# Second-layer attention: the masked per-head key tile is built on the scalar engine instead of the vector engine

A Trainium2 kernel in raw Bass, reviewed for correctness before it was run.

## The reference

~~~python
import numpy as np
import jax
import jax.numpy as jnp
def _softmax(x, axis=-1):
    return jax.nn.softmax(x, axis=axis)
def _gelu(x):
    return jax.nn.gelu(x, approximate=True)
def _silu(x):
    return jax.nn.silu(x)
def _sigmoid(x):
    return jax.nn.sigmoid(x)
def _layernorm(x, axis=-1, eps=1e-05):
    m = jnp.mean(x, axis=axis, keepdims=True)
    v = jnp.var(x, axis=axis, keepdims=True)
    return (x - m) / jnp.sqrt(v + eps)
def _scatter_add(tgt, idx, src, axis=0):
    return tgt.at[idx].add(src)
def _segment_sum(src, seg, n):
    return jax.ops.segment_sum(src, seg, n)
kernel_name = 'mk_flamingo_gated_d2_seqx_r8_1a248c'
def setup_inputs(seed: int=0):
    np.random.seed(seed)
    _w = jnp.asarray
    def _rec_inputs():
        import jax
        import jax.numpy as jnp
        _rk = jax.random.key(seed)
        x = -0.0003929 + 0.9999 * jax.random.normal(jax.random.fold_in(_rk, 1), (64, 128, 128), jnp.float32)
        _lenS = 128 - jax.random.randint(jax.random.fold_in(_rk, 7), (64,), 0, max(1, 128 // 4) + 1, jnp.int32)
        _lenS2 = 77 - jax.random.randint(jax.random.fold_in(_rk, 8), (64,), 0, max(1, 77 // 4) + 1, jnp.int32)
        _ctx_1024P = jax.random.normal(jax.random.fold_in(_rk, 11), (64, 16, 128), jnp.float32)
        _ctx_1024c = jax.random.dirichlet(jax.random.fold_in(_rk, 511), 0.3 * jnp.ones((16,), jnp.float32), (64, 77))
        _ctx_1024t = jnp.einsum('bsk,bkd->bsd', _ctx_1024c, _ctx_1024P)
        _ctx_1024t = _ctx_1024t * jax.lax.rsqrt(jnp.mean(jnp.square(_ctx_1024t)) + 1e-12) * 0.953939
        ctx_1024 = 4.13588e-05 + 0.999923 * (_ctx_1024t + 0.3 * jax.random.normal(jax.random.fold_in(_rk, 611), (64, 77, 128), jnp.float32))
        _g = jax.random.normal(jax.random.fold_in(_rk, 9001), (2, 2), jnp.float32)
        _g = jnp.sign(_g) * jnp.maximum(jnp.abs(_g), 1.0) + (_g == 0) * 1.0
        g_xattn = _g[0]
        g_ffn = _g[1]
        return (x, ctx_1024, g_xattn, g_ffn)
    x, ctx_1024, g_xattn, g_ffn = _rec_inputs()
    def _L0_xattn_setup():
        import jax, jax.numpy as jnp
        import numpy as np
        DIM = 128
        HEADS = 8
        DIM_HEAD = 64
        INNER = HEADS * DIM_HEAD
        SCALE = DIM_HEAD ** (-0.5)
        EPS = 1e-05
        def _layernorm(x, gamma, beta):
            mu = jnp.mean(x, axis=-1, keepdims=True)
            var = jnp.var(x, axis=-1, keepdims=True)
            return (x - mu) * jax.lax.rsqrt(var + EPS) * gamma + beta
        key = jax.random.key(seed)
        ks = jax.random.split(key, 6)
        x = jax.random.normal(ks[0], (4, 512, DIM), dtype=jnp.float32)
        media = jax.random.normal(ks[1], (4, 256, DIM), dtype=jnp.float32)
        gamma = jnp.ones((DIM,), dtype=jnp.float32)
        beta = jnp.zeros((DIM,), dtype=jnp.float32)
        Wq = jax.random.normal(ks[2], (DIM, INNER), dtype=jnp.float32) * DIM ** (-0.5)
        Wkv = jax.random.normal(ks[3], (DIM, 2 * INNER), dtype=jnp.float32) * DIM ** (-0.5)
        Wout = jax.random.normal(ks[4], (INNER, DIM), dtype=jnp.float32) * INNER ** (-0.5)
        return {'x': x, 'media': media, 'gamma': gamma, 'beta': beta, 'Wq': Wq, 'Wkv': Wkv, 'Wout': Wout}
    _L0_xattn_all = _L0_xattn_setup()
    _L0_xattn_in = {k: v for k, v in _L0_xattn_all.items() if k in ('gamma', 'beta', 'Wq', 'Wkv', 'Wout')}
    del _L0_xattn_all
    def _L0_ffn_setup():
        import jax, jax.numpy as jnp
        import numpy as np
        D_MODEL, EXPERT_DIM, NUM_EXPERTS, TOP_K = (128, 256, 16, 2)
        SEQ_LEN, BATCH = (256, 2)
        key = jax.random.key(seed)
        ks = jax.random.split(key, 8)
        s_d = 1.0 / np.sqrt(D_MODEL)
        s_h = 1.0 / np.sqrt(EXPERT_DIM)
        return {'x': jax.random.normal(ks[0], (SEQ_LEN, BATCH, D_MODEL), jnp.float32), 'Wg': jax.random.uniform(ks[1], (D_MODEL, NUM_EXPERTS), jnp.float32, -s_d, s_d), 'bg': jax.random.uniform(ks[2], (NUM_EXPERTS,), jnp.float32, -s_d, s_d), 'bias': jnp.zeros((NUM_EXPERTS,), jnp.float32), 'W1': jax.random.uniform(ks[3], (NUM_EXPERTS, D_MODEL, EXPERT_DIM), jnp.float32, -s_d, s_d), 'b1': jax.random.uniform(ks[4], (NUM_EXPERTS, EXPERT_DIM), jnp.float32, -s_d, s_d), 'W2': jax.random.uniform(ks[5], (NUM_EXPERTS, EXPERT_DIM, D_MODEL), jnp.float32, -s_h, s_h), 'b2': jax.random.uniform(ks[6], (NUM_EXPERTS, D_MODEL), jnp.float32, -s_h, s_h)}
    _L0_ffn_all = _L0_ffn_setup()
    _L0_ffn_in = {k: v for k, v in _L0_ffn_all.items() if k in ('Wg', 'bg', 'bias', 'W1', 'b1', 'W2', 'b2')}
    del _L0_ffn_all
    def _L1_xattn_setup():
        import jax, jax.numpy as jnp
        import numpy as np
        D_MODEL = 128
        NUM_HEADS = 16
        D_K = D_MODEL // NUM_HEADS
        B, S = (4, 256)
        key = jax.random.key(seed)
        ks = jax.random.split(key, 11)
        scale = 1.0 / np.sqrt(D_MODEL)
        inp = {'query': jax.random.normal(ks[0], (B, S, D_MODEL), dtype=jnp.float32), 'key': jax.random.normal(ks[1], (B, S, D_MODEL), dtype=jnp.float32), 'value': jax.random.normal(ks[2], (B, S, D_MODEL), dtype=jnp.float32), 'Wq': jax.random.normal(ks[3], (D_MODEL, D_MODEL), dtype=jnp.float32) * scale, 'bq': jnp.zeros((D_MODEL,), dtype=jnp.float32), 'Wk': jax.random.normal(ks[4], (D_MODEL, D_MODEL), dtype=jnp.float32) * scale, 'bk': jnp.zeros((D_MODEL,), dtype=jnp.float32), 'Wv': jax.random.normal(ks[5], (D_MODEL, D_MODEL), dtype=jnp.float32) * scale, 'bv': jnp.zeros((D_MODEL,), dtype=jnp.float32), 'Wo': jax.random.normal(ks[6], (D_MODEL, D_MODEL), dtype=jnp.float32) * scale, 'bo': jnp.zeros((D_MODEL,), dtype=jnp.float32)}
        return inp
    _L1_xattn_all = _L1_xattn_setup()
    _L1_xattn_in = {k: v for k, v in _L1_xattn_all.items() if k in ('Wq', 'bq', 'Wk', 'bk', 'Wv', 'bv', 'Wo', 'bo')}
    del _L1_xattn_all
    def _L1_ffn_setup():
        import jax, jax.numpy as jnp
        import numpy as np
        FEATURES = 128
        D_IN = 128
        def fp8_gemm_optimized(x, input_scale, kernel, kernel_scale):
            s_in = input_scale[0]
            s_k = kernel_scale[0]
            x_q = (x.astype(jnp.float32) / s_in).astype(jnp.float8_e4m3fn)
            k_q = (kernel.astype(jnp.float32) / s_k).astype(jnp.float8_e4m3fn)
            y = jnp.dot(x_q.astype(jnp.float32), k_q.astype(jnp.float32), preferred_element_type=jnp.float32)
            return y * (s_in * s_k)
        key = jax.random.key(seed)
        kx, kk, kb = jax.random.split(key, 3)
        x = jax.random.normal(kx, (4, 1024, D_IN), dtype=jnp.float32)
        limit = np.sqrt(6.0 / (D_IN + FEATURES)).astype(np.float32)
        kernel = jax.random.uniform(kk, (D_IN, FEATURES), dtype=jnp.float32, minval=-limit, maxval=limit).astype(jnp.bfloat16)
        input_scale = jnp.ones((1,), dtype=jnp.float32)
        kernel_scale = jnp.ones((1,), dtype=jnp.float32)
        bias = jnp.zeros((FEATURES,), dtype=jnp.bfloat16)
        return {'x': x, 'kernel': kernel, 'input_scale': input_scale, 'kernel_scale': kernel_scale, 'bias': bias}
    _L1_ffn_all = _L1_ffn_setup()
    _L1_ffn_in = {k: v for k, v in _L1_ffn_all.items() if k in ('kernel', 'input_scale', 'kernel_scale', 'bias')}
    del _L1_ffn_all
    return {'x': x, 'ctx_1024': ctx_1024, 'g_xattn': g_xattn, 'g_ffn': g_ffn, 'L0_xattn_gamma': _L0_xattn_in['gamma'], 'L0_xattn_beta': _L0_xattn_in['beta'], 'L0_xattn_Wq': _L0_xattn_in['Wq'], 'L0_xattn_Wkv': _L0_xattn_in['Wkv'], 'L0_xattn_Wout': _L0_xattn_in['Wout'], 'L0_ffn_Wg': _L0_ffn_in['Wg'], 'L0_ffn_bg': _L0_ffn_in['bg'], 'L0_ffn_bias': _L0_ffn_in['bias'], 'L0_ffn_W1': _L0_ffn_in['W1'], 'L0_ffn_b1': _L0_ffn_in['b1'], 'L0_ffn_W2': _L0_ffn_in['W2'], 'L0_ffn_b2': _L0_ffn_in['b2'], 'L1_xattn_Wq': _L1_xattn_in['Wq'], 'L1_xattn_bq': _L1_xattn_in['bq'], 'L1_xattn_Wk': _L1_xattn_in['Wk'], 'L1_xattn_bk': _L1_xattn_in['bk'], 'L1_xattn_Wv': _L1_xattn_in['Wv'], 'L1_xattn_bv': _L1_xattn_in['bv'], 'L1_xattn_Wo': _L1_xattn_in['Wo'], 'L1_xattn_bo': _L1_xattn_in['bo'], 'L1_ffn_kernel': _L1_ffn_in['kernel'], 'L1_ffn_input_scale': _L1_ffn_in['input_scale'], 'L1_ffn_kernel_scale': _L1_ffn_in['kernel_scale'], 'L1_ffn_bias': _L1_ffn_in['bias']}
def reference(x, ctx_1024, g_xattn, g_ffn, L0_xattn_gamma, L0_xattn_beta, L0_xattn_Wq, L0_xattn_Wkv, L0_xattn_Wout, L0_ffn_Wg, L0_ffn_bg, L0_ffn_bias, L0_ffn_W1, L0_ffn_b1, L0_ffn_W2, L0_ffn_b2, L1_xattn_Wq, L1_xattn_bq, L1_xattn_Wk, L1_xattn_bk, L1_xattn_Wv, L1_xattn_bv, L1_xattn_Wo, L1_xattn_bo, L1_ffn_kernel, L1_ffn_input_scale, L1_ffn_kernel_scale, L1_ffn_bias):
    import jax
    import jax.numpy as jnp
    def _L0_xattn_ref(x, media, gamma, beta, Wq, Wkv, Wout):
        import jax, jax.numpy as jnp
        import numpy as np
        DIM = 128
        HEADS = 8
        DIM_HEAD = 64
        INNER = HEADS * DIM_HEAD
        SCALE = DIM_HEAD ** (-0.5)
        EPS = 1e-05
        def _layernorm(x, gamma, beta):
            mu = jnp.mean(x, axis=-1, keepdims=True)
            var = jnp.var(x, axis=-1, keepdims=True)
            return (x - mu) * jax.lax.rsqrt(var + EPS) * gamma + beta
        b, n, _ = x.shape
        j = media.shape[1]
        xn = _layernorm(x, gamma, beta)
        q = xn @ Wq
        kv = media @ Wkv
        k, v = jnp.split(kv, 2, axis=-1)
        q = q.reshape(b, n, HEADS, DIM_HEAD).transpose(0, 2, 1, 3) * SCALE
        k = k.reshape(b, j, HEADS, DIM_HEAD).transpose(0, 2, 1, 3)
        v = v.reshape(b, j, HEADS, DIM_HEAD).transpose(0, 2, 1, 3)
        sim = jnp.einsum('bhid,bhjd->bhij', q, k)
        sim = sim - jax.lax.stop_gradient(jnp.max(sim, axis=-1, keepdims=True))
        attn = jax.nn.softmax(sim, axis=-1)
        out = jnp.einsum('bhij,bhjd->bhid', attn, v)
        out = out.transpose(0, 2, 1, 3).reshape(b, n, INNER)
        return out @ Wout
    def _L0_ffn_ref(x, Wg, bg, bias, W1, b1, W2, b2):
        import jax, jax.numpy as jnp
        import numpy as np
        D_MODEL, EXPERT_DIM, NUM_EXPERTS, TOP_K = (128, 256, 16, 2)
        SEQ_LEN, BATCH = (256, 2)
        logits = jnp.einsum('sbd,de->sbe', x, Wg) + bg + bias
        vals, idx = jax.lax.top_k(logits, TOP_K)
        w = jax.nn.softmax(vals - jnp.max(vals, axis=-1, keepdims=True), axis=-1)
        cw = jnp.einsum('sbk,sbke->sbe', w, jax.nn.one_hot(idx, NUM_EXPERTS, dtype=x.dtype))
        h = jax.nn.relu(jnp.einsum('sbd,edh->esbh', x, W1) + b1[:, None, None, :])
        y = jnp.einsum('esbh,ehd->esbd', h, W2) + b2[:, None, None, :]
        out = jnp.einsum('esbd,sbe->sbd', y, cw)
        return out
    def _L1_xattn_ref(query, key, value, Wq, bq, Wk, bk, Wv, bv, Wo, bo):
        import jax, jax.numpy as jnp
        import numpy as np
        D_MODEL = 128
        NUM_HEADS = 16
        D_K = D_MODEL // NUM_HEADS
        B, S = (4, 256)
        b, sq, _ = query.shape
        sk = key.shape[1]
        Q = query @ Wq + bq
        K = key @ Wk + bk
        V = value @ Wv + bv
        Q = Q.reshape(b, sq, NUM_HEADS, D_K).transpose(0, 2, 1, 3)
        K = K.reshape(b, sk, NUM_HEADS, D_K).transpose(0, 2, 1, 3)
        V = V.reshape(b, sk, NUM_HEADS, D_K).transpose(0, 2, 1, 3)
        scores = jnp.einsum('bhqd,bhkd->bhqk', Q, K) / jnp.sqrt(jnp.float32(D_K))
        attn = jax.nn.softmax(scores, axis=-1)
        out = jnp.einsum('bhqk,bhkd->bhqd', attn, V)
        out = out.transpose(0, 2, 1, 3).reshape(b, sq, D_MODEL)
        return out @ Wo + bo
    def _L1_ffn_ref(x, kernel, input_scale, kernel_scale, bias):
        import jax, jax.numpy as jnp
        import numpy as np
        FEATURES = 128
        D_IN = 128
        def fp8_gemm_optimized(x, input_scale, kernel, kernel_scale):
            s_in = input_scale[0]
            s_k = kernel_scale[0]
            x_q = (x.astype(jnp.float32) / s_in).astype(jnp.float8_e4m3fn)
            k_q = (kernel.astype(jnp.float32) / s_k).astype(jnp.float8_e4m3fn)
            y = jnp.dot(x_q.astype(jnp.float32), k_q.astype(jnp.float32), preferred_element_type=jnp.float32)
            return y * (s_in * s_k)
        dtype = jnp.bfloat16
        x = x.astype(dtype)
        orig_shape = x.shape
        x2 = x.reshape(-1, x.shape[-1])
        y = fp8_gemm_optimized(x2, input_scale, kernel, kernel_scale)
        y = y.astype(dtype) + bias
        return y.reshape(orig_shape[:-1] + (FEATURES,))
    x = x + jnp.tanh(g_xattn[0]) * _L0_xattn_ref(_layernorm(x, axis=-1), ctx_1024, L0_xattn_gamma, L0_xattn_beta, L0_xattn_Wq, L0_xattn_Wkv, L0_xattn_Wout)
    x = x + jnp.tanh(g_ffn[0]) * _L0_ffn_ref(_layernorm(x, axis=-1), L0_ffn_Wg, L0_ffn_bg, L0_ffn_bias, L0_ffn_W1, L0_ffn_b1, L0_ffn_W2, L0_ffn_b2)
    x = x + jnp.tanh(g_xattn[1]) * _L1_xattn_ref(_layernorm(x, axis=-1), ctx_1024, ctx_1024, L1_xattn_Wq, L1_xattn_bq, L1_xattn_Wk, L1_xattn_bk, L1_xattn_Wv, L1_xattn_bv, L1_xattn_Wo, L1_xattn_bo)
    x = x + jnp.tanh(g_ffn[1]) * _L1_ffn_ref(_layernorm(x, axis=-1), L1_ffn_kernel, L1_ffn_input_scale, L1_ffn_kernel_scale, L1_ffn_bias)
    return x
_drawn_inputs = setup_inputs
def setup_inputs(seed=0):
    import zlib
    import numpy as np
    out = dict(_drawn_inputs(seed))
    spreads = {'g_ffn': (-1.0, 0.2),
     'L0_xattn_gamma': (1.0, 0.2),
     'L0_xattn_beta': (0.0, 0.297),
     'L0_ffn_bias': (0.0, 0.1),
     'L1_xattn_bq': (0.0, 0.333),
     'L1_xattn_bk': (0.0, 0.8),
     'L1_xattn_bv': (0.0, 0.1),
     'L1_xattn_bo': (0.0, 0.1),
     'L1_ffn_bias': (0.0, 0.1)}
    factors = {'L0_ffn_b1': 4.159, 'L0_ffn_b2': 2.741}
    for name, (base, spread) in spreads.items():
        noise = np.random.default_rng([zlib.crc32(name.encode()), seed]).standard_normal(out[name].shape)
        drawn = base * np.exp(spread * noise) if base else spread * noise
        out[name] = jnp.asarray(drawn.astype(out[name].dtype))
    for name, factor in factors.items():
        out[name] = (out[name] * factor).astype(out[name].dtype)
    return out
~~~

## The kernel before

This version passed the check below.

Parts that the change does not touch are left out, as marked.

~~~python
import concourse.bass as bass
from concourse import mybir
from contextlib import ExitStack
F32 = mybir.dt.float32
BF16 = mybir.dt.bfloat16
I32 = mybir.dt.int32
ALU = mybir.AluOpType
ACT = mybir.ActivationFunctionType
X = mybir.AxisListType.X
P = 128
class Step:
    def __init__(self, value, place, count, turn=None, per_turn=2, edge=True):
        self.value, self.place, self.count, self.turn, self.per_turn = value, place, count, turn, per_turn
        self.edge = edge and isinstance(value, int)
    def at(self, lag):
        if isinstance(self.value, int):
            b = self.value - lag
            return b if 0 <= b < self.count else None
        return self.value - lag
    def par(self, lag):
        return (self.place - lag) % 2
    def ring(self, lag, size):
        return (self.place - lag) % size
    def seen(self, lag, now=0):
        n = self.value - lag + now
        return min(max(n, 0), self.count) if isinstance(n, int) else n
# ... lines 27 to 39 left out
class Experts:
    def __init__(self, engine, table):
        self.engine, self.table, self.words = engine, table, {}
    def of(self, t, lag):
        if isinstance(t.value, int):
            word, k = divmod(t.at(lag), 4)
# ... lines 46 to 58 left out
def flamingo_two_layers(nc, a, out, xs_dram, ys_dram, J):
    NB, N, D = a["x"].shape
    CW = a["ctxA"].shape[2]
    H0 = 8
    DH0 = a["WqT"].shape[0]
    BODY, SLOT = P // 2, P // H0
    REST = J - BODY
# ... lines 66 to 68 left out
    NE, EH, _ = a["W2"].shape
    HQ = EH // P
    WS = EH + HQ
    EPS = 1e-5
    NCH = 2
    CB = NB // NCH
    NT = (2 * CB * N + NE * (P - 1)) // P
    GT = 4
    NT += -NT % (4 * GT)
    NG_B = NT // GT
    HB0 = H0 // 2
    SIDE = HB0 * J
    GH = 4
    NG = H1 // GH
    KEYS = P // GH
    NKB = -(-J // KEYS)
    KW = NKB * KEYS
    LAST_KEYS = J - (NKB - 1) * KEYS
    assert NKB == 3 and KW <= P and a["ctxC"].shape[2] == KW + KEYS
    SETUP_STEPS = 12
    ROUTE_STEPS = 19
    ROW_AT = 8
    BV_AT = 16
    TAIL = NKB * P
    LOOP0 = 16
    LAST_LAG_A, LAST_LAG_B, LAST_LAG_C = 6, 6, 16
    LOOPB = 32
    LEADC = LAST_LAG_C + 1
    TURN = 8
    PICK_LAG = 10
    EARLY = CB - CB // 4
    AHEAD = 4
    ONE_A_STEP = 26
    ROUTE0 = CB + LAST_LAG_A
    ROUTE0 += -ROUTE0 % TURN
    COUNT_AT = CB + PICK_LAG
    SCATTER_AT = COUNT_AT + 3
    SCATTER_STEPS = 25
    assert ROUTE0 <= COUNT_AT and SCATTER_AT < ROUTE0 + TURN
    ctx = ExitStack()
    with ctx:
        def sb(name, shape, dt=F32):
            return ctx.enter_context(nc.sbuf_tensor(name, shape, dt))
        def sem(name):
            return ctx.enter_context(nc.semaphore(name))
        XR = sb("residual", [P, NB, D])
        XN = sb("moe_in", [P, NB, D])
# ... lines 116 to 118 left out
        LG = sb("logits", [P, NB, NE])
        WT = [sb(f"gate_w{k}", [P, NB]) for k in range(2)]
        POS = [sb(f"slot{k}", [P, NB], I32) for k in range(2)]
        ETI = sb("tile_experts", [1, NCH * NT // 4], I32)
# ... lines 123 to 125 left out
        onesb = sb("onesb", [P, P], BF16)
        iotaD = sb("rank_of_expert", [P, NE])
        tau = sb("tile_start", [P, 1])
        nfirst = sb("not_first", [P, NE, CB])
        mask4 = sb("head_of_row", [P, GH])
        mhalf = sb("minus_half", [P, 2])
        epsa = sb("eps_columns", [P, 2])
        epsc = sb("eps_columns1", [P, 2])
        tg = sb("tanh_gates", [P, 4])
        gamma = sb("gamma", [P, 1])
        beta = sb("beta", [P, 1])
        wgs = sb("wg", [P, NE])
        lbias = sb("logit_bias", [P, 2, NE])
        T0 = sb("wk_wq", [P, H0, D])
        VW = sb("wv_wo", [P, H0, D])
        wq1 = sb("wq1", [P, D])
        wk1 = sb("wk1", [P, D])
        wv1 = sb("wv1", [P, D])
        wo1 = sb("wo1", [P, D])
        bq1 = sb("bq1", [P, 1])
        bk1 = sb("bk1", [P, 1])
        bv1 = sb("bv1", [P, 1])
        bv1b = sb("bv1_columns", [P, D])
        bo1 = sb("bo1", [P, D])
        kf = sb("ffn_kernel", [P, D], BF16)
        kq = sb("ffn_kernel_q", [P, D], BF16)
        sc = sb("ffn_scales", [P, 2])
        scr = sb("ffn_rscales", [P, 2])
        scm = sb("ffn_scale_product", [P, 1])
        fbias = sb("ffn_bias", [P, D], BF16)
        ZR, ZP = NT * P // CB, P // 2
        zt = sb("zeros", [ZP, ZR // ZP * D])
        PS = ctx.enter_context(nc.psum_tensor("PS", [P, 8, 512], F32))
        AW = 16500
        arena = sb("arena", [P, AW])
        class Carver:
            def __init__(self):
                self.at = 0
            def __call__(self, width, parts=P):
                v = arena[0:parts, self.at:self.at + width]
                self.at += width
                assert self.at <= AW, self.at
                return v
# ... lines 169 to 178 left out
        KA = [ca(H0 * 2 * J) for _ in range(2)]
# ... lines 180 to 229 left out
        xb4 = [cc(D // 2).bitcast(BF16) for _ in range(2)]
        z4 = [cc(D) for _ in range(4)]
        c4 = [cc(D) for _ in range(2)]
        q4 = cc(D)
        n4 = cc(D)
        t4 = cc(D)
        xq4 = [cc(D // 2).bitcast(BF16) for _ in range(2)]
        xqT4 = [cc(D // 2).bitcast(BF16) for _ in range(2)]
        y4 = [cc(D // 2).bitcast(BF16) for _ in range(2)]
        y4b = [cc(D // 2).bitcast(BF16) for _ in range(2)]
        nbc = [cc(2) for _ in range(2)]
        ob = [cc(D) for _ in range(2)]
        cs = Carver()
        cs.at = after_a
        wqT = cs(H0 * D, DH0)
        wkT = cs(H0 * D, DH0)
        ksz = cs(D)
        ksc = cs(D)
        ksq = cs(D)
        wvT, woH = (XN[0:DH0, k * H0:(k + 1) * H0, :].rearrange("p h d -> p (h d)") for k in range(2))
        names = """w_loaded w1_loaded moe_loaded ms consts mask_made
            t0_mm t0_cp tanh_made kq_step bv_mm lb_made gamma_made xs_zeroed0 xs_zeroed1
            x_loaded ctx_loaded stats1 agg1 var_made rsa_made eps_made xn1_made xT1_mm xT1_cp KA_mm KA_cp V0_mm V0_cp S0_mm mx0_made
            S0_sub exp0 sm0_made rd0_made P0_made PT0_mm PT0_cp PN0_cleared Y0_mm x1_made
            stats2 agg2 xn2_made XN_kept xT2_mm xT2_cp lg_mm lg_made
            ro ro_slots ro_row pick ro_e ro_cnt ro_et ro_done ro_exp scat_made0 scat_made1
            xs_loaded0 xs_loaded1 xsT_mm xsT_cp w1t_made hT_mm hT_made y_mm y_made ys_stored0 ys_stored1
            gy_made0 gy_made1 ctxc_loaded c_consts u_made x2_made x2b_made stats3 agg3 varc_made rsc_made nb_made xn3_made xT3_mm xT3_cp
            QT_mm QT_cp KT_mm KB_made S1_mm mx1_made mxT_mm mxT_cp ST_mm exp1 V1_mm V1_cp den_mm rd1_made num_mm OT1_made
            Y1_mm x3_made stats4 agg4 xb4_made z4_made
            m4_made c4_made t4_made q4_made n4_made xq4_made xqT_mm xqT_cp y4_mm y4_made y4b_made ob_made out_stored0 out_stored1""".split()
        s = {n: sem(n) for n in names}
        block = ctx.enter_context(nc.Block())
        xs_flat = [xs_dram[c] for c in range(NCH)]
        ys_flat = [ys_dram[c] for c in range(NCH)]
        x_rows = a["x"].rearrange("b n d -> (b n) d")
        out_rows = out.rearrange("b n d -> (b n) d")
        w2_rows = a["W2"].rearrange("e h d -> (e h) d")
        ctx_rows = a["ctxA"].rearrange("b d j -> (b d) j")
        ctxc_rows = a["ctxC"].rearrange("b d j -> (b d) j")
        def apart(engine):
            engine.nop(nofuse=True)
        def gathered(b, k):
# ... lines 273 to 302 left out
        def _(sp):
# ... lines 304 to 342 left out
            with sp.Fori(CB // 8, NB // 8) as turn:
                for p in range(8):
# ... lines 345 to 354 left out
                    else:
                        sp.dma_start(b2s[:, bass.ds(e, 1), :].rearrange("p o h -> p (o h)"),
                                     a["b2"][bass.ds(e, 1), :].to_broadcast([P, D])).then_inc(s["moe_loaded"], 16)
            def scattered(c):
                sp.wait_ge(s[f"xs_zeroed{c}"], 16 * CB)
# ... lines 360 to 367 left out
            def store_group(c, g, p):
                sp.wait_ge(s["y_made"], g * GT + GT)
                apart(sp)
                wait_free(sp, s[f"ys_stored{p}"], (g - p) * 8)
                sp.dma_start(ys_flat[c][bass.ds((g - c * NG_B) * (GT * P), GT * P), :].rearrange("(k p) d -> p k d", p=P),
                             yb[p]).then_inc(s[f"ys_stored{p}"], 16)
            sp.wait_ge(s["lg_made"], NB)
            sp.wait_ge(s["XN_kept"], NB)
# ... lines 376 to 409 left out
        def _(pool):
# ... lines 411 to 415 left out
            g.memset(nfirst[:, :, :], 1.0).then_inc(s["ms"], 1)
            g.memset(mask4[:, :], 1.0).then_inc(s["ms"], 1)
            g.memset(zt[:, :], 0.0).then_inc(s["ms"], 1)
            g.memset(one16, 1.0).then_inc(s["ms"], 1)
# ... lines 420 to 436 left out
            for q in range(P // 32):
                m = mask4[32 * q:32 * q + 32, :]
                wait_free(pool, s["mask_made"], 2 * q)
                g.affine_select(out=m, in_=m, compare_op=ALU.is_ge, fill=0.0, base=0,
                                pattern=[[-DH1, GH]], channel_multiplier=1).then_inc(s["mask_made"], 1)
                pool.wait_ge(s["mask_made"], 2 * q + 1)
                g.affine_select(out=m, in_=m, compare_op=ALU.is_ge, fill=0.0, base=DH1 - 1,
                                pattern=[[DH1, GH]], channel_multiplier=-1).then_inc(s["mask_made"], 1)
# ... lines 445 to 509 left out
            for q in range(GH):
# ... lines 511 to 522 left out
                g.tensor_copy(wvm.rearrange("q (h g e) -> q h g e", h=GH, g=NG)[:, q, :, q * DH1:(q + 1) * DH1],
                              wv1[:, :].rearrange("q (g e) -> q g e", g=NG)[:, :, q * DH1:(q + 1) * DH1]).then_inc(s["c_consts"], 1)
            pool.wait_ge(s["c_consts"], 4 + 5 * GH)
            def gather(b, k):
                p = b % 2
# ... lines 528 to 533 left out
            for p in range(2):
                pool.wait_ge(s[f"ys_stored{p}"], NG_B // 2 * 16)
            def gathers_of(t):
                if t < AHEAD:
# ... lines 538 to 540 left out
            def step_c(t):
                if (b := t.at(12)) is not None:
                    wait_edge(pool, t, s["z4_made"], b + 1)
                    wait_free(pool, s["xq4_made"], b)
                    apart(pool)
                    g.tensor_scalar(n4, z4[t.ring(12, 4)], FP8_TOP, 0.0, ALU.mult, ALU.mult).then_inc(s["n4_made"], 1)
                if (b := t.at(3)) is not None:
                    pool.wait_ge(s["xn3_made"], b + 1)
# ... lines 549 to 555 left out
                for b, k in gathers_of(t.value)[:-1]:
                    wait_free(pool, s["ST_mm"], t.seen(6, 1))
                    gather(b, k)
                if (b := t.at(12)) is not None:
# ... lines 560 to 568 left out
                for b, k in gathers_of(t.value)[-1:]:
                    wait_free(pool, s["num_mm"], t.seen(7, 1))
                    gather(b, k)
                one, two = t.at(1), t.at(8)
# ... lines 573 to 590 left out
            for first, last, peeled in c_spans(AHEAD):
                def step(t):
                    if t.value == CB - EARLY + AHEAD:
                        for p in range(2):
                            pool.wait_ge(s[f"ys_stored{p}"], NCH * NG_B // 2 * 16)
                    step_c(t)
                run_steps(pool, NB, first, last, peeled, step, TURN, LEADC)
        @block.scalar
        def _(act):
            A = nc.scalar
            def cp(o, i, done):
                A.activation(o, i, ACT.Copy).then_inc(s[done], 1)
            act.wait_ge(s["w_loaded"], 16 * len(loads))
            A.activation(tg[:, :], tg[:, :], ACT.Tanh).then_inc(s["tanh_made"], 1)
            for k in range(4):
                folded = T0 if k < 2 else VW
                act.wait_ge(s["t0_mm"], k + 1)
                cp(folded[:, k % 2 * 4:k % 2 * 4 + 4, :].rearrange("p h d -> p (h d)"), PS[:, k, :], "t0_cp")
            A.activation(gamma[:, :], gamma[:, :], ACT.Copy, scale=(1.0 + EPS) ** -0.5).then_inc(s["gamma_made"], 1)
            act.wait_ge(s["gamma_made"], 1)
            def step_a(t):
                if (b := t.at(3)) is not None:
                    act.wait_ge(s["S0_sub"], b + 1)
                    wait_free(act, s["P0_made"], 2 * (b - 1))
                    A.activation(P0[t.par(3)], S0[t.par(3)], ACT.Exp, scale=DH0 ** -0.5).then_inc(s["exp0"], 1)
                if (b := t.at(0)) is not None:
                    half, width = t.ring(0, 2), H0 // 2 * 2 * J
# ... lines 618 to 623 left out
                if (b := t.at(1)) is not None:
                    act.wait_ge(s["xT1_mm"], b + 1)
                    wait_free(act, s["S0_mm"], b - 1)
                    A.activation(xT1[t.par(1)], PS[:, 5, 3 * D:], ACT.Identity, bias=beta[:, 0:1],
                                 scale=gamma[:, 0:1]).then_inc(s["xT1_cp"], 1)
                if (b := t.at(6)) is not None:
                    wait_free(act, s["lg_mm"], b - 1)
# ... lines 631 to 655 left out
            def step_b(t):
                if (b := t.at(3)) is not None:
# ... lines 658 to 660 left out
                    for q in range(HQ):
                        A.activation(hT[w][:, q * P:(q + 1) * P], PS[:, 3 + b % 3, q * P:(q + 1) * P], ACT.Relu,
                                     bias=w1t[w][:, EH + q:EH + q + 1]).then_inc(s["hT_made"], 1)
                if (b := t.at(0)) is not None:
                    act.wait_ge(s["xsT_mm"], b + 1)
# ... lines 666 to 668 left out
            def step_c(t):
                wait_free(act, s["ST_mm"], t.seen(6, 1))
                if (b := t.at(13)) is not None:
                    wait_edge(act, t, s["xqT_mm"], b + 1)
# ... lines 673 to 678 left out
                if (b := t.at(6)) is not None:
                    if isinstance(b, int) and b == 0:
                        for p in range(2):
                            act.wait_ge(s[f"ys_stored{p}"], NCH * NG_B // 2 * 16)
                    wait_edge(act, t, s["num_mm"], b - 1)
                    A.activation(PT1[t.par(6)].rearrange("q (g w) -> q g w", g=NG), PS[:, 4:4 + NG, 0:TAIL], ACT.Exp,
                                 scale=DH1 ** -0.5).then_inc(s["exp1"], 1)
                if (b := t.at(4)) is not None:
                    wait_edge(act, t, s["QT_mm"], b + 1)
                    wait_edge(act, t, s["ST_mm"], b - 1)
                    A.activation(QT1[t.par(4)], PS[:, 4, TAIL:], ACT.Identity, bias=bq1[:, 0:1]).then_inc(s["QT_cp"], 1)
                if (b := t.at(2)) is not None:
                    act.wait_ge(s["nb_made"], b + 1)
                    wait_free(act, s["xT3_mm"], b - 1)
                    A.activation(xn3[t.par(2)], res(b), ACT.Identity, bias=nbc[t.par(0)][:, 0:1],
                                 scale=rsc[t.par(1)][:, 0:1]).then_inc(s["xn3_made"], 1)
                if (b := t.at(6)) is not None:
                    act.wait_ge(s["V1_mm"], b + 1)
                    wait_edge(act, t, s["mxT_mm"], t.seen(5, 1))
                    wait_edge(act, t, s["num_mm"], b - 1)
                    cp(V1[t.par(6)], PS[:, 2, 0:TAIL], "V1_cp")
                if (b := t.at(14)) is not None:
                    wait_edge(act, t, s["y4_mm"], b + 1)
                    wait_free(act, s["y4b_made"], b - 1)
                    A.activation(y4[t.par(14)], PS[:, 6, TAIL:], ACT.Copy, scale=scm[:, 0:1]).then_inc(s["y4_made"], 1)
                if (b := t.at(5)) is not None:
                    wait_edge(act, t, s["mxT_mm"], b + 1)
                    wait_edge(act, t, s["V1_mm"], t.seen(6, 1))
                    A.activation(nmT1, PS[:, 2, TAIL:], ACT.Copy, scale=-1.0).then_inc(s["mxT_cp"], 1)
                if (b := t.at(9)) is not None:
                    act.wait_ge(s["nb_made"], b + 8)
                    wait_free(act, s["z4_made"], b - 1)
                    A.activation(xb4[t.par(9)], res(b), ACT.Identity, bias=nbc[t.par(0)][:, 1:2],
                                 scale=rsc[t.par(1)][:, 1:2]).then_inc(s["xb4_made"], 1)
                if (b := t.at(10)) is not None:
                    act.wait_ge(s["xb4_made"], b + 1)
                    wait_free(act, s["xq4_made"], b - 3)
                    A.activation(z4[t.ring(10, 4)], xb4[t.par(10)], ACT.Copy, scale=scr[:, 0:1]).then_inc(s["z4_made"], 1)
            def step_b_ahead(t):
                step_b(t)
                for c in range(AHEAD - 1):
                    if t.value == ahead_at(c) + 1:
                        step_c(ahead_step(c))
            run_steps(act, NCH * NT, 0, NCH * NT + LAST_LAG_B, True, step_b_ahead, LOOPB, LAST_LAG_B + 2)
            for span in c_spans(AHEAD - 1):
                run_steps(act, NB, *span, step_c, TURN, LEADC)
        @block.vector
        def _(dve):
            V = nc.vector
            chain = {"kq_step": 0, "ro": 0}
            def link(ins, name):
# ... lines 730 to 732 left out
            dve.wait_ge(s["w_loaded"], 16 * len(loads))
            V.tensor_tensor(lbias[:, 0, :], lbias[:, 0, :], lbias[:, 1, :], ALU.add).then_inc(s["lb_made"], 1)
            dve.wait_ge(s["lb_made"], 1)
            dve.wait_ge(s["tanh_made"], 1)
            dve.wait_ge(s["eps_made"], 3)
            def stats(src, st, mv, sname, aname, b, last_use):
# ... lines 739 to 745 left out
            def normed(o, src, mv, rs, done):
                V.tensor_scalar(o, src, mv[:, 0:1], rs[:, 1:2], ALU.subtract, ALU.mult).then_inc(s[done], 1)
            def gather_a(src, st, sname, aname, b):
                wait_free(dve, s[aname], b)
# ... lines 750 to 768 left out
            def normed_a(o, src, mv, rs, done):
                V.tensor_scalar(o, src, mv[:, 0:1], rs, ALU.subtract, ALU.mult).then_inc(s[done], 1)
            def step_a(t):
                def pick_some(third):
# ... lines 773 to 955 left out
            def route_words(c):
# ... lines 957 to 963 left out
                V.scalar_tensor_tensor(ETI[:, c * words:(c + 1) * words], pq[:, 0:words, 1], 256.0, pq[:, 0:words, 0],
                                       ALU.mult, ALU.add).then_inc(s["ro_done"], 1)
            for first, last, peeled in a_spans():
                def step(t):
# ... lines 968 to 986 left out
                link(V.tensor_tensor(kq[:, :], ksq, ksz, ALU.add), "kq_step")
                assert chain["kq_step"] == SETUP_STEPS
            def beside(t):
                if t == 0:
                    route_pads(1)
                if t == 1:
                    route_places(1)
                if t in (2, 4):
                    route_masked(1, t // 2 - 1)
                if t in (3, 5):
                    route_slots(1, t // 2 - 1)
                if t == 6:
                    route_tiles(1)
                if t == ROW_AT:
                    route_row(1, PS[0:1, 6 + ROW_AT % 2, 2 * D:3 * D])
                if t == ROW_AT + 2:
                    route_words(1)
                if t == ROW_AT + 4:
                    route_weights(1)
                if t == BV_AT - 2:
                    dve.wait_ge(s["w1_loaded"], 16 * len(loads1))
                    link(V.tensor_scalar(bv1b[:, :], ident[:, :], 0.0, bv1[:, 0:1], ALU.mult, ALU.add), "kq_step")
                if t == BV_AT:
                    dve.wait_ge(s["bv_mm"], 1)
                    link(V.tensor_tensor(bo1[:, :], bo1[:, :], PS[:, 6 + BV_AT % 2, 2 * D:3 * D], ALU.add), "kq_step")
                if t == BV_AT + 1:
                    link(V.tensor_scalar(bo1[:, :], bo1[:, :], tg[:, 1:2], None, ALU.mult), "kq_step")
                if t == BV_AT + 2:
                    kernel_scaled()
                if t == BV_AT + 4:
                    kernel_steps()
                if t == BV_AT + 6:
                    kernel_rounded()
                if t == BV_AT + 8:
                    kernel_kept()
            dve.wait_ge(s["consts"], 6)
            dve.wait_ge(s["moe_loaded"], 3 * 16 * NE)
            dve.wait_ge(s["ro_done"], 1)
            experts = Experts(dve, ETI)
            def step_b(t):
                if t.value == NT + 1:
                    dve.wait_ge(s["ro_done"], NCH)
                if (b := t.at(6)) is not None:
                    p = t.par(6)
# ... lines 1031 to 1033 left out
                    if k % GT == 0:
                        wait_free(dve, s[f"ys_stored{k // GT}"], (b - k) * 2)
                        apart(dve)
                    V.tensor_tensor(yb[k // GT][:, k % GT, :], PS[:, 6 + p, 0:D],
# ... lines 1038 to 1045 left out
            def step_c(t):
# ... lines 1047 to 1053 left out
                if (b := t.at(1)) is not None:
                    p = t.par(1)
                    dve.wait_ge(s[f"gy_made{p}"], (b - p) * 16 + 32)
                    wait_free(dve, s["x2_made"], b)
                    V.scalar_tensor_tensor(uc, gathered(b, 0), WT[0][:, bass.ds(b, 1)], res(b), ALU.mult, ALU.add).then_inc(s["u_made"], 1)
                if (b := t.at(11)) is not None:
                    p = t.par(11)
# ... lines 1061 to 1067 left out
                if one is not None or two is not None:
                    cols = slice(0 if one is not None else 1, 2 if two is not None else 1)
                    dve.wait_ge(s["rsc_made"], t.value - 1)
                    wait_free(dve, s["xn3_made"], t.seen(3))
                    wait_free(dve, s["xb4_made"], t.seen(10))
                    V.scalar_tensor_tensor(nbc[t.par(0)][:, cols], mvc[t.par(1)].rearrange("q (l c) -> q l c", c=2)[:, cols, 0],
                                           -1.0, rsc[t.par(1)][:, cols], ALU.mult, ALU.mult).then_inc(s["nb_made"], 1)
                if (b := t.at(1)) is not None:
                    p = t.par(1)
                    dve.wait_ge(s["u_made"], b + 1)
                    V.scalar_tensor_tensor(res(b), gathered(b, 1), WT[1][:, bass.ds(b, 1)], uc, ALU.mult, ALU.add).then_inc(s["x2_made"], 1)
                wait_free(dve, s["KT_mm"], t.seen(4, 1))
                if (b := t.at(8)) is not None:
                    wait_edge(dve, t, s["Y1_mm"], b + 1)
                    wait_edge(dve, t, s["x2b_made"], b + 1)
                    V.scalar_tensor_tensor(res(b), PS[:, 0, D:2 * D], tg[:, 1:2], res(b), ALU.mult,
                                           ALU.add).then_inc(s["x3_made"], 1)
                if (b := t.at(4)) is not None:
                    if isinstance(b, int) and b == 0:
                        for p in range(2):
                            dve.wait_ge(s[f"ys_stored{p}"], NCH * NG_B // 2 * 16)
                    wait_edge(dve, t, s["Y1_mm"], t.seen(8, 1))
                    wait_edge(dve, t, s["ST_mm"], b - 1)
                    V.scalar_tensor_tensor(KB1[t.par(4)].rearrange("q (h k) -> q h k", h=GH),
                                           PS[:, 0, 0:KW].rearrange("q (o k) -> q o k", o=1).to_broadcast([P, GH, KW]),
                                           bk1[:, 0:1],
                                           mask4[:, :].rearrange("q (h o) -> q h o", o=1).to_broadcast([P, GH, KW]),
                                           ALU.add, ALU.mult).then_inc(s["KB_made"], 1)
                if (b := t.at(8)) is not None:
                    dve.wait_ge(s["x3_made"], b + 1)
                    wait_edge(dve, t, s["agg4"], b)
                    apart(dve)
                    V.bn_stats(st4, res(b)).then_inc(s["stats4"], 1)
                if (b := t.at(1)) is not None:
                    dve.wait_ge(s["x2_made"], b + 1)
                    wait_edge(dve, t, s["agg3"], b)
                    apart(dve)
                    V.bn_stats(st3, res(b)).then_inc(s["stats3"], 1)
                if (b := t.at(7)) is not None:
                    dve.wait_ge(s["den_mm"], b + 1)
                    wait_free(dve, s["OT1_made"], b)
                    V.reciprocal(rd1, PS[:, 1, 0:P]).then_inc(s["rd1_made"], 1)
                if (b := t.at(1)) is not None:
                    dve.wait_ge(s["stats3"], b + 1)
                    wait_free(dve, s["nb_made"], t.value - 2)
                    apart(dve)
                    V.bn_aggr(mvc[t.par(0)][:, 0:2], st3).then_inc(s["agg3"], 1)
                if (b := t.at(8)) is not None:
                    dve.wait_ge(s["stats4"], b + 1)
# ... lines 1117 to 1119 left out
                if (b := t.at(7)) is not None:
                    dve.wait_ge(s["num_mm"], b + 1)
                    wait_free(dve, s["rd1_made"], b + 1)
                    wait_edge(dve, t, s["Y1_mm"], b)
                    V.tensor_tensor(OT1, PS[:, 3, 0:P], rd1, ALU.mult).then_inc(s["OT1_made"], 1)
                one, two = t.at(1), t.at(8)
                if one is not None or two is not None:
# ... lines 1127 to 1134 left out
                if (b := t.at(11)) is not None:
                    p = t.par(11)
                    dve.wait_ge(s["m4_made"], b + 1)
                    V.tensor_scalar(c4[p], c4[p], FP8_LEAST, FP8_ROUND, ALU.max, ALU.mult).then_inc(s["c4_made"], 1)
                if (b := t.at(16)) is not None:
                    p = t.par(16)
                    dve.wait_ge(s["y4b_made"], b + 1)
                    wait_free(dve, s[f"out_stored{p}"], (b - p) * 8)
                    V.scalar_tensor_tensor(ob[p], y4b[p], tg[:, 3:4], res(b), ALU.mult, ALU.add).then_inc(s["ob_made"], 1)
            def step_b_ahead(t):
                step_b(t)
# ... lines 1146 to 1152 left out
        def _(pe):
            T = nc.tensor
# ... lines 1155 to 1157 left out
            for h in range(H0):
                last = mm(PS[:, h // 4, (h % 4) * D:(h % 4 + 1) * D], wkT[:, h * D:(h + 1) * D], wqT[:, h * D:(h + 1) * D])
                if h % 4 == 3:
                    last.then_inc(s["t0_mm"], 1)
            for odd in range(2):
                for k in range(H0 // 2):
                    h = 2 * k + odd
                    last = mm(PS[:, 2 + odd, k * D:(k + 1) * D], wvT[:, h * D:(h + 1) * D], woH[:, h * D:(h + 1) * D])
                last.then_inc(s["t0_mm"], 1)
            pe.wait_ge(s["t0_cp"], 4)
            pe.wait_ge(s["consts"], 6)
            def count(c):
# ... lines 1170 to 1175 left out
            def step_a(t):
# ... lines 1177 to 1186 left out
                def keys_through(bank):
                    if (b := t.at(0)) is not None:
# ... lines 1189 to 1197 left out
                        if bank == 1:
                            last.then_inc(s["KA_mm"], 1)
                wait_free(pe, s["V0_cp"], 2 * t.seen(3))
                keys_through(0)
                wait_free(pe, s["PT0_cp"], 2 * t.seen(4))
                if (b := t.at(5)) is not None:
                    p = t.par(5)
# ... lines 1205 to 1210 left out
                keys_through(1)
                wait_free(pe, s["lg_made"], t.seen(6))
                if (b := t.at(1)) is not None:
                    pe.wait_ge(s["xn1_made"], b + 1)
# ... lines 1215 to 1219 left out
                if (b := t.at(3)) is not None:
# ... lines 1221 to 1224 left out
                    last.then_inc(s["V0_mm"], 1)
                    wait_free(pe, s["KA_cp"], t.seen(0, 1))
                    for odd in range(2):
                        first = at + BODY + odd * SLOT
# ... lines 1229 to 1240 left out
                if (b := t.at(4)) is not None:
# ... lines 1242 to 1246 left out
                    pe.wait_ge(s["P0_made"], 2 * b + 2)
                    wait_free(pe, s["KA_cp"], t.seen(0, 1))
                    T.transpose(PS[:, 7, SIDE:SIDE + P], PN0[p][:, H0 * BODY:], ident[:, :]).then_inc(s["PT0_mm"], 1)
            for span in a_spans():
# ... lines 1251 to 1262 left out
            def step_b(t):
                if t.value == NT + 6:
                    pe.wait_ge(s["ro_done"], NCH)
                if (b := t.at(6)) is not None:
                    p = t.par(6)
# ... lines 1268 to 1275 left out
                    if t.value == BV_AT:
                        pe.wait_ge(s["kq_step"], 1)
                        mm(PS[:, 6 + p, 2 * D:3 * D], bv1b[:, :], wo1[:, :]).then_inc(s["bv_mm"], 1)
                    if t.value == BV_AT + 2:
                        pe.wait_ge(s["kq_step"], 2)
                    for q in range(2):
                        last = mm(PS[:, 6 + p, 0:D], hT[w][:, q * P:(q + 1) * P],
# ... lines 1283 to 1298 left out
            run_steps(pe, NCH * NT, 0, NCH * NT + LAST_LAG_B, True, step_b, LOOPB, LAST_LAG_B + 2)
            pe.wait_ge(s["y_made"], NCH * NT)
            pe.wait_ge(s["c_consts"], 4 + 5 * GH)
            pe.wait_ge(s["kq_step"], SETUP_STEPS)
            pe.wait_ge(s["w1_loaded"], 16 * len(loads1))
            def step_c(t):
                strips = [slice(KEYS * g, KEYS * (g + 1)) for g in range(NG)]
                wait_free(pe, s["QT_cp"], t.seen(4))
                wait_edge(pe, t, s["exp1"], t.seen(6))
                wait_edge(pe, t, s["xT3_cp"], t.seen(3))
                wait_edge(pe, t, s["xqT_cp"], t.seen(13))
                if (b := t.at(4)) is not None:
                    mm(PS[:, 4, TAIL:], wq1[:, :], xT3[t.par(4)]).then_inc(s["QT_mm"], 1)
                if (b := t.at(3)) is not None:
                    pe.wait_ge(s["xn3_made"], b + 1)
                    T.transpose(PS[:, 5, TAIL:], xn3[t.par(3)], ident[:, :]).then_inc(s["xT3_mm"], 1)
                wait_free(pe, s["y4_made"], t.seen(14))
                if (b := t.at(14)) is not None:
                    mm(PS[:, 6, TAIL:], xqT4[t.par(14)], kq[:, :]).then_inc(s["y4_mm"], 1)
                if (b := t.at(13)) is not None:
                    pe.wait_ge(s["xq4_made"], b + 1)
                    T.transpose(PS[:, 7, TAIL:TAIL + D // 2].bitcast(BF16), xq4[t.par(13)], identb[:, :]).then_inc(s["xqT_mm"], 1)
                wait_free(pe, s["OT1_made"], t.seen(7))
                wait_free(pe, s["mxT_cp"], t.seen(5))
                for made, lag in (("x3_made", 8), ("KB_made", 4), ("rd1_made", 7), ("V1_cp", 6)):
                    wait_edge(pe, t, s[made], t.seen(lag))
                if (b := t.at(5)) is not None:
                    for g in range(NG):
                        keys = KB1[t.par(5)][strips[g], :].rearrange("q (h k) -> q h k", h=GH)[:, :, 0:J]
                        last = mm(PS[:, g, 0:GH * J], QT1[t.par(5)][strips[g], :], keys)
                    last.then_inc(s["S1_mm"], 1)
                if (b := t.at(6)) is not None:
                    for c in range(NKB):
                        block_c = slice(c * P, (c + 1) * P)
                        for g in range(NG):
                            mm(PS[:, 4 + g, block_c], one_hot[strips[g], block_c], nmT1[strips[g], :], stop=False)
                        for g in range(NG):
                            last = mm(PS[:, 4 + g, block_c], KB1[t.par(6)][strips[g], block_c], QT1[t.par(6)][strips[g], :],
                                      start=False)
                    last.then_inc(s["ST_mm"], 1)
                wait_free(pe, s["mx1_made"], 2 * t.seen(5, 1) - 1)
                if (b := t.at(8)) is not None:
                    mm(PS[:, 0, D:2 * D], OT1, wo1[:, :]).then_inc(s["Y1_mm"], 1)
                if (b := t.at(4)) is not None:
                    pe.wait_ge(s["ctxc_loaded"], b * 16 + 16)
                    mm(PS[:, 0, 0:KW], wk1[:, :], ctxc[t.ring(4, 4)][:, 0:KW]).then_inc(s["KT_mm"], 1)
                wait_free(pe, s["mx1_made"], 2 * t.seen(5, 1))
                if (b := t.at(5)) is not None:
                    T.transpose(PS[:, 2, TAIL:], mx1, ident[:, :]).then_inc(s["mxT_mm"], 1)
# ... lines 1348 to 1355 left out
                if (b := t.at(7)) is not None:
# ... lines 1357 to 1362 left out
                    last.then_inc(s["den_mm"], 1)
                    wait_edge(pe, t, s["V1_cp"], b + 1)
                    for c in range(NKB):
                        for g in range(NG):
# ... lines 1367 to 1372 left out
EXP_BITS = 0x7F800000
# ... lines 1374 to 1376 left out
_INS = {"x": "x", "g_xattn": "g_xattn", "g_ffn": "g_ffn", "gamma": "L0_xattn_gamma", "beta": "L0_xattn_beta",
# ... lines 1378 to 1383 left out
def kernel(**inputs):
# ... lines 1385 to 1409 left out
    for name, v in data.items():
        arrays[f"in_{name}"] = v
        aps[name] = nc.dram_tensor(f"in_{name}", v.shape, mybir.dt.from_np(v.dtype), kind="ExternalInput").ap()
    out = nc.dram_tensor("out", data["x"].shape, F32, kind="ExternalOutput").ap()
# ... lines 1414 to 1416 left out
    xs = [nc.dram_tensor(f"moe_rows{c}", (nt * 128, dd), F32, kind="Internal").ap() for c in range(2)]
    ys = [nc.dram_tensor(f"moe_results{c}", (nt * 128, dd), F32, kind="Internal").ap() for c in range(2)]
# ... lines 1419 to 1422 left out
~~~

## The change

The masked key tile KB1 of the second attention layer, (K + bk) * mask, moves from one vector instruction to four scalar-engine activations, one per head of a row group. Each activation uses the head's mask column as scale and a precomputed masked bias column `bk4` as bias. This takes a 384-column PSUM-source operation off the busy vector queue. `KB_made` now rises by GH per batch row, and the tensor engine waits for that count on every trip.

~~~diff
--- before.py
+++ after.py
@@ -143,8 +143,9 @@
         wv1 = sb("wv1", [P, D])
         wo1 = sb("wo1", [P, D])
         bq1 = sb("bq1", [P, 1])
         bk1 = sb("bk1", [P, 1])
+        bk4 = sb("bk_of_head", [P, GH])
         bv1 = sb("bv1", [P, 1])
         bv1b = sb("bv1_columns", [P, D])
         bo1 = sb("bo1", [P, D])
         kf = sb("ffn_kernel", [P, D], BF16)
@@ -247,9 +248,9 @@
         ksc = cs(D)
         ksq = cs(D)
         wvT, woH = (XN[0:DH0, k * H0:(k + 1) * H0, :].rearrange("p h d -> p (h d)") for k in range(2))
         names = """w_loaded w1_loaded moe_loaded ms consts mask_made
-            t0_mm t0_cp tanh_made kq_step bv_mm lb_made gamma_made xs_zeroed0 xs_zeroed1
+            t0_mm t0_cp tanh_made kq_step bv_mm bk4_made lb_made gamma_made xs_zeroed0 xs_zeroed1
             x_loaded ctx_loaded stats1 agg1 var_made rsa_made eps_made xn1_made xT1_mm xT1_cp KA_mm KA_cp V0_mm V0_cp S0_mm mx0_made
             S0_sub exp0 sm0_made rd0_made P0_made PT0_mm PT0_cp PN0_cleared Y0_mm x1_made
             stats2 agg2 xn2_made XN_kept xT2_mm xT2_cp lg_mm lg_made
             ro ro_slots ro_row pick ro_e ro_cnt ro_et ro_done ro_exp scat_made0 scat_made1
@@ -704,8 +705,19 @@
                 if (b := t.at(5)) is not None:
                     wait_edge(act, t, s["mxT_mm"], b + 1)
                     wait_edge(act, t, s["V1_mm"], t.seen(6, 1))
                     A.activation(nmT1, PS[:, 2, TAIL:], ACT.Copy, scale=-1.0).then_inc(s["mxT_cp"], 1)
+                if (b := t.at(4)) is not None:
+                    if isinstance(b, int) and b == 0:
+                        act.wait_ge(s["bk4_made"], 1)
+                        for p in range(2):
+                            act.wait_ge(s[f"ys_stored{p}"], NCH * NG_B // 2 * 16)
+                    act.wait_ge(s["KT_mm"], b + 1)
+                    wait_edge(act, t, s["Y1_mm"], t.seen(8, 1))
+                    wait_edge(act, t, s["ST_mm"], b - 1)
+                    for h in range(GH):
+                        A.activation(KB1[t.par(4)][:, h * KW:(h + 1) * KW], PS[:, 0, 0:KW], ACT.Identity,
+                                     bias=bk4[:, h:h + 1], scale=mask4[:, h:h + 1]).then_inc(s["KB_made"], 1)
                 if (b := t.at(9)) is not None:
                     act.wait_ge(s["nb_made"], b + 8)
                     wait_free(act, s["z4_made"], b - 1)
                     A.activation(xb4[t.par(9)], res(b), ACT.Identity, bias=nbc[t.par(0)][:, 1:2],
@@ -1004,8 +1016,10 @@
                 if t == ROW_AT + 4:
                     route_weights(1)
                 if t == BV_AT - 2:
                     dve.wait_ge(s["w1_loaded"], 16 * len(loads1))
+                    dve.wait_ge(s["mask_made"], 2 * P // 32)
+                    V.tensor_scalar(bk4[:, :], mask4[:, :], bk1[:, 0:1], None, ALU.mult).then_inc(s["bk4_made"], 1)
                     link(V.tensor_scalar(bv1b[:, :], ident[:, :], 0.0, bv1[:, 0:1], ALU.mult, ALU.add), "kq_step")
                 if t == BV_AT:
                     dve.wait_ge(s["bv_mm"], 1)
                     link(V.tensor_tensor(bo1[:, :], bo1[:, :], PS[:, 6 + BV_AT % 2, 2 * D:3 * D], ALU.add), "kq_step")
@@ -1085,15 +1099,8 @@
                 if (b := t.at(4)) is not None:
                     if isinstance(b, int) and b == 0:
                         for p in range(2):
                             dve.wait_ge(s[f"ys_stored{p}"], NCH * NG_B // 2 * 16)
-                    wait_edge(dve, t, s["Y1_mm"], t.seen(8, 1))
-                    wait_edge(dve, t, s["ST_mm"], b - 1)
-                    V.scalar_tensor_tensor(KB1[t.par(4)].rearrange("q (h k) -> q h k", h=GH),
-                                           PS[:, 0, 0:KW].rearrange("q (o k) -> q o k", o=1).to_broadcast([P, GH, KW]),
-                                           bk1[:, 0:1],
-                                           mask4[:, :].rearrange("q (h o) -> q h o", o=1).to_broadcast([P, GH, KW]),
-                                           ALU.add, ALU.mult).then_inc(s["KB_made"], 1)
                 if (b := t.at(8)) is not None:
                     dve.wait_ge(s["x3_made"], b + 1)
                     wait_edge(dve, t, s["agg4"], b)
                     apart(dve)
@@ -1319,10 +1326,11 @@
                     pe.wait_ge(s["xq4_made"], b + 1)
                     T.transpose(PS[:, 7, TAIL:TAIL + D // 2].bitcast(BF16), xq4[t.par(13)], identb[:, :]).then_inc(s["xqT_mm"], 1)
                 wait_free(pe, s["OT1_made"], t.seen(7))
                 wait_free(pe, s["mxT_cp"], t.seen(5))
-                for made, lag in (("x3_made", 8), ("KB_made", 4), ("rd1_made", 7), ("V1_cp", 6)):
+                for made, lag in (("x3_made", 8), ("rd1_made", 7), ("V1_cp", 6)):
                     wait_edge(pe, t, s[made], t.seen(lag))
+                wait_free(pe, s["KB_made"], GH * t.seen(4))
                 if (b := t.at(5)) is not None:
                     for g in range(NG):
                         keys = KB1[t.par(5)][strips[g], :].rearrange("q (h k) -> q h k", h=GH)[:, :, 0:J]
                         last = mm(PS[:, g, 0:GH * J], QT1[t.par(5)][strips[g], :], keys)
~~~

## The check

The check is the build for the chip, then a run in the instruction-level simulator with its race detector on. The run must end, and the outputs must be finite and agree with the reference within bounds. The ways it can end:

A. it passes
B. a data race: two accesses to the same memory (SBUF, PSUM or DRAM) that nothing orders, a PSUM bank conflict among them
C. a semaphore race: a wait that different increments can meet, or an increment or clear that is not ordered with a wait and can change what the wait sees
D. deadlock or hang: instructions wait on each other for ever, whether the build finds the cycle, the simulator stops, or the run times out
E. NaN or inf turns up in an output or on the way
F. wrong values: finite, but they differ from the reference by more than the check allows
G. a read of memory that was never written or still holds another tile's data, or an access out of bounds
H. the build refuses the kernel: no space, an operand or instruction that the hardware rules do not allow, or a check of the builder such as low-precision accumulation
I. the chip stops the program with an error

## The review, before the run

**PSUM bank 0: least trusted.** In phase C this bank holds three things.
- The scores `PS[:, g, 0:GH * J]` at g = 0.
- Y1 in `PS[:, 0, D:2 * D]`.
- The keys in `PS[:, 0, 0:KW]`.

PE against each reader is ordered.
- S1 of step t waits `wait_free(pe, s["KB_made"], GH * t.seen(4))`, so ACT has finished with the previous keys.
- `OT1_made` at `t.seen(7)` follows x3 of step t-1 in DVE order.
- Y1 and KT follow the first half of `mx1_made`.
- The new ACT block waits `KT_mm >= b + 1`. KT follows Y1 in PE order, so PE has left the bank.

The two readers are not ordered against each other. In step t, DVE runs `V.scalar_tensor_tensor(res(b), PS[:, 0, D:2 * D], ...)` for lag 8, after waiting for `KT_mm` at `t.seen(4, 1)` = t-3. ACT reads `PS[:, 0, 0:KW]` for lag 4 after waiting for the same count, b+1 = t-3.

ACT never waits for `x3_made`, and DVE never waits for this step's `KB_made`. The next PE instruction that joins the two is S1 of step t+1. Before the change, both reads were on DVE and queue order kept them apart.

For example, at t = 20 DVE reads Y1 of row 12 while ACT reads K of row 16, in the same bank and on all four quadrants. The case exists for every step from 8 to 67.

The columns are disjoint, but the Trainium skill's page "PSUM — Partial Sum Buffer" counts a ScalarE read against a VectorE read of one bank and quadrant as a collision. The visible phase-C reads fit a one-engine-per-bank layout: ACT reads banks 4 to 7, and DVE read banks 0, 1 and 3. Bank 2 is shared, but with PE handshakes between readers. The change breaks that for bank 0. The remaining doubt is whether the detector flags two reads.

**KB1 reuse: safe.** Row b overwrites the buffer of row b-2, last read by ST at lag 6 in the same step. `wait_edge` for `ST_mm` may vanish inside the loop. The opening `wait_free(act, s["ST_mm"], t.seen(6, 1))` demands t-5 = b-1 completions, which includes row b-2.

**KB_made counts: safe.** There are four increments per row and 256 in all. S1 at step t needs row t-5, and the wait is 4(t-4), exactly through that row. Draining steps clamp to 256. The wait became unconditional, which is needed because `OT1_made` no longer implies it.

**Arena overlap: safe.** At b = 0 ACT waits for both `ys_stored` totals, as DVE did. These imply that phase B has finished. The ahead steps reach only step 2 on ACT, so lag 4 is not among them.

**bk4: safe.** DVE waits for `w1_loaded` and `mask_made >= 8`. Four quadrants with two selects each give 8. ACT waits for `bk4_made` before its first use, which also orders its reads of `mask4`.

**Deadlock: none found.** ACT's KB waits for KT of the same step, and PE reaches KT without needing ACT's KB of that step. In steady state, KT precedes the mxT that `nmT1` already waits for.

**Shapes and initialisation: safe.** KW = 96 and GH*KW = 384 = TAIL. The four slices fill the old (h k) layout. KT writes all 96 columns read.

**Numerics: safe.** `mask*K + mask*bk` equals `(K + bk)*mask` for a 0/1 mask, up to rounding. Identity with pointer bias and scale is already used for xn3.

**Build: probably safe.** `bk4` takes 16 bytes per partition before padding, and there is one more semaphore. Hidden allocations leave a small doubt about space.

A 28%, B 62%, C 2%, D 2%, E 1%, F 1%, G 1%, H 2%, I 1%

Forecast: B.

## The result

The version failed with a data race.

~~~text
PsumBankConflict: PSUM bank conflict (core 0): Activation READ(PS) and the earlier DVE READ(PS) both use PSUM bank 0, partitions 0-31, and nothing orders them: the earlier instruction is DVE instruction #1468 and engine Activation is only synchronized with DVE instructions through #1466. Two engines may not access one 2048-byte PSUM bank within the same 32-partition quadrant at the same time, reads included and whether or not their bytes overlap (here partitions 0-127 on DVE and 0-127 on Activation): the bank is one single-ported RAM per partition and the hardware does not arbitrate. On trn2 the NEFF runs to completion and NRT reports TRAINIUM_NC_ERROR_TYPE_PSUM_COLLISION (NRT_EXEC_COMPLETED_WITH_ERR, code 1004), a colliding read can return corrupted data and a colliding Activation or DVE write is mostly dropped; measured for every pairing of a PE write, an Activation read or write and a DVE read or write in one block, clean across quadrants and across banks. Order the two with a semaphore wait, or put them on different banks. (neuron-cc's scheduler fences such pairs, in a pass concourse does not run; Tile serializes the accesses to each PSUM bank.)
Prior Instruction I-15365 : DVE TensorScalarPtr wait:S[x2b_made]>=1 out=[dt.float32@residual_set:[[8192, 128], [1, 128]]] in=[dt.float32@PS_set+128:[[4096, 128], [1, 128]], dt.float32@tanh_gates_set+1:[[4, 128], [1, 1]], dt.float32@residual_set:[[8192, 128], [1, 128]]] op0=AluOpType.mult reverse0=False op1=AluOpType.add reverse1=False apply_transpose=False is_tensor_scalar_addr=False is_scalar_tensor_tensor=True is_tensor_tensor_scan=False negate_second_output=False  update:S[x3_made]++1
Current Instruction I-7029 : ACT Activation wait:S[ST_mm]>=3 out=[dt.float32@arena_set+3072:[[16500, 128], [1, 96]]] in=[dt.float32@PS_set:[[4096, 128], [1, 96]], dt.float32@bk_of_head_set:[[4, 128], [1, 1]], dt.float32@head_of_row_set:[[4, 128], [1, 1]], 0] func=ActivationFunctionType.Identity  update:S[KB_made]++1
~~~

## The repair

A later version passed the same check. Against the failing version:

~~~diff
--- before.py
+++ after.py
@@ -706,18 +706,19 @@
                     wait_edge(act, t, s["mxT_mm"], b + 1)
                     wait_edge(act, t, s["V1_mm"], t.seen(6, 1))
                     A.activation(nmT1, PS[:, 2, TAIL:], ACT.Copy, scale=-1.0).then_inc(s["mxT_cp"], 1)
                 if (b := t.at(4)) is not None:
                     if isinstance(b, int) and b == 0:
                         act.wait_ge(s["bk4_made"], 1)
                         for p in range(2):
                             act.wait_ge(s[f"ys_stored{p}"], NCH * NG_B // 2 * 16)
                     act.wait_ge(s["KT_mm"], b + 1)
+                    wait_free(act, s["x3_made"], t.seen(8, 1))
                     wait_edge(act, t, s["Y1_mm"], t.seen(8, 1))
                     wait_edge(act, t, s["ST_mm"], b - 1)
                     for h in range(GH):
                         A.activation(KB1[t.par(4)][:, h * KW:(h + 1) * KW], PS[:, 0, 0:KW], ACT.Identity,
                                      bias=bk4[:, h:h + 1], scale=mask4[:, h:h + 1]).then_inc(s["KB_made"], 1)
                 if (b := t.at(9)) is not None:
                     act.wait_ge(s["nb_made"], b + 8)
                     wait_free(act, s["z4_made"], b - 1)
                     A.activation(xb4[t.par(9)], res(b), ACT.Identity, bias=nbc[t.par(0)][:, 1:2],
~~~

## Why

**The fault.** The change moved one of the vector engine's reads of PSUM bank 0 to the scalar engine, and nothing replaced the order that the vector queue had given it after the residual add of the same step.

- The vector engine still adds the attention output: `V.scalar_tensor_tensor(res(b), PS[:, 0, D:2 * D], tg[:, 1:2], res(b), ALU.mult, ...)`, at lag 8.
- The scalar engine now reads the keys from the same bank, at lag 4: `A.activation(KB1[t.par(4)][:, h * KW:(h + 1) * KW], PS[:, 0, 0:KW], ACT.Identity, ...)`.

Before the change both were vector instructions of one step, with the residual add first.

**The trip.** The tool's waits fix the step.
- The prior instruction carries `wait:S[x2b_made]>=1`. The code's wait is `b + 1`, so b = 0, and lag 8 gives t = 8.
- The current instruction carries `wait:S[ST_mm]>=3`. The code's wait is `b - 1`, so b = 4, and lag 4 also gives t = 8.
- The bias and mask operands stand at offset 0, so this is the activation with h = 0.

Step 8 is the first in which both reads exist.

**Why nothing orders them.** At t = 8 the vector engine's wait is `KT_mm` at `t.seen(4, 1)` = 8 - 4 + 1 = 5. The scalar engine's wait is `KT_mm` at `b + 1` = 5. One tensor-engine event therefore releases both readers.

The line `wait_edge(act, t, s["Y1_mm"], t.seen(8, 1))` waits for the matmul that writes Y1. It does not wait for the vector instruction that reads Y1. The tool agrees: the reader is DVE #1468, and Activation is synchronized "through #1466".

**The repair.** One line was added: `wait_free(act, s["x3_made"], t.seen(8, 1))`. At t = 8 it asks for 8 - 8 + 1 = 1. That count arrives when the residual add of row 0, the reported prior instruction, completes. In general it asks for t - 7, which includes row t - 8, the row added in that step.

The opposite order was already there. The next step's residual add waits for that step's `KT_mm` (step 68 has no keys; its add waits for `Y1_mm`, a matmul issued after the same `KB_made` wait). The tensor engine reaches that matmul only after `wait_free(pe, s["KB_made"], GH * t.seen(4))`. At step t + 1 this is 4(t - 3), which covers all four activations of row t - 4.

With the new wait the two readers alternate in bank 0, so the line cures the fault and does not merely silence the check. The version with it passed. The `Y1_mm` wait beneath it is now implied, because the residual add itself follows Y1.

**What plays no part.** The bias column `bk4`, the counts of `KB_made`, the `ys_stored` waits and the leftover vector block for lag 4 are unchanged by the repair.

**Not settled.** The report shows one conflict. From the lines shown, steps 9 to 67 have the same gap, but no separate run shows them. The bodies of `wait_free` and `wait_edge` are left out. Placing Y1 or the keys in another bank is another possible cure (not run). The time that the added wait costs is not shown.

## On a chip

Yes, if the two reads overlap in time. The Trainium skill's "PSUM — Partial Sum Buffer" reports measured collisions between a ScalarE read and a VectorE read of one bank and quadrant even at disjoint columns: the run ends with status 1004 and the readers mostly get wrong data, here the masked keys or the residual. No chip run of this kernel is shown, so how often the reads would overlap is open.

## The review in hindsight

The review named the fault and chose the right letter. The deciding step was to treat the two readers of bank 0 as a pair of their own, after each had been ordered against the tensor engine: "ACT never waits for `x3_made`, and DVE never waits for this step's `KB_made`."

It also put numbers on the shared release. Both sides wait for `KT_mm` at t - 3, which is 5 at the reported step. Its range "every step from 8 to 67" begins at the step that the tool's waits give.

It did not let the disjoint columns close the question, and held the pair against the bank-and-quadrant rule. Its remaining doubt, "whether the detector flags two reads", was reasonable: the skill page speaks of the hardware, and only the run showed that the checker applies the same rule. The missing wait it named, on `x3_made`, is the one that the repair adds.

## What to carry to other kernels

When an instruction that touches PSUM moves to another engine, list every other access of that bank by the old engine. Queue order kept those apart from it, and now each pair that shares a bank and quadrant must be ordered through semaphores. Count read against read, and disjoint columns of one bank, as conflicts. A wait on the matmul that wrote the bank does not order two engines that both read it: the second reader needs a wait, direct or through another engine, that implies the first reader's completion.
